# A change to a kernel

A Trainium2 kernel in raw Bass. Each change is traced through the code before it is run; then its result is given, and at the end why.

## The inputs

From the reference program:

~~~python
kernel_name = 'mk_flamingo_gated_d1_seqx_r4_2bcc33'
~~~

The reference program's inputs, by name, type and shape:

~~~text
x: float32 [8, 256, 512]
ctx_2048: float32 [8, 256, 512]
mask_Bx1x2048_fk1: float32 [8, 1, 512]
g_xattn: float32 [1]
g_ffn: float32 [1]
L0_xattn_Wq: float32 [256, 256]
L0_xattn_bq: float32 [256]
L0_xattn_Wk: float32 [256, 256]
L0_xattn_bk: float32 [256]
L0_xattn_Wv: float32 [256, 256]
L0_xattn_bv: float32 [256]
L0_ffn_Wr: float32 [32, 512]
L0_ffn_U: float32 [32, 512, 16]
L0_ffn_V: float32 [32, 16, 512]
L0_ffn_attr: float32 [32, 32]
L0_ffn_Wa: float32 [1, 32]
~~~

## The kernel

This version passes the check below. Parts that the changes do not touch are left out, as marked.

~~~python
import concourse.bass as bass
from concourse import mybir
from contextlib import ExitStack
F32 = mybir.dt.float32
F32R = mybir.dt.float32r
ALU = mybir.AluOpType
ACT = mybir.ActivationFunctionType
AX_X = mybir.AxisListType.X
B, C, T = 8, 256, 512
D = 16
HG = 4
NG = 4
NT = T // 128
NC = C // 128
UNITS = HG * NT
E_, R = 32, 16
WU_COLS = E_ + E_ * R
FHALF = WU_COLS // 2
S0 = (FHALF - E_) // R
NEG = -1000000.0
EPS = 1e-5
LOAD_DMAS = 6
SENT = -3.0e38
PICK = 3.0e38
def build(nc, x, ctx_, mask, mask_cols, g_x, g_f, wqT, wkT, wvT, bq, bk, bv, wu, v2, attr, wa, out):
    with ExitStack() as st_:
        def sb(name, shape, dt=F32):
            return st_.enter_context(nc.sbuf_tensor(name, shape, dt))
        def sem(name):
            return st_.enter_context(nc.semaphore(name))
        def scratch(name, shape):
            return nc.dram_tensor(name, shape, F32, kind="Internal").ap()
        q_parts = scratch("q_parts", (B * NC * 2 * 128, T))
        k_parts = scratch("k_parts", (B * NC * 3 * 128, T))
        q_mask_rows = scratch("q_mask_rows", (B * 4, T))
        k_mask_rows = scratch("k_mask_rows", (B * 4, T))
# ... lines 37 to 64 left out
        mask_bc = sb("mask_bc", [128, T])
        qf, kf = sb("qf", [128, T]), sb("kf", [128, T])
        q_hi, q_lo = sb("q_hi", [128, T], F32R), sb("q_lo", [128, T], F32R)
        k_hi, k_lo = sb("k_hi", [128, T], F32R), sb("k_lo", [128, T], F32R)
        qa = sb("qa", [128, NG, HG, T], F32R)
        ka = sb("ka", [128, NG, HG, T], F32R)
# ... lines 71 to 123 left out
        m8q_hi, m8q_lo, m8k_hi, m8k_lo = hT_hi[0:B], hT_lo[0:B], zT_hi[0:B], zT_lo[0:B]
        def bank(name):
            return st_.enter_context(nc.psum_tensor(name, [128, 512], F32))
# ... lines 127 to 133 left out
        zeroed_v, zeroed_p = sem("zeroed_v"), sem("zeroed_p")
# ... lines 135 to 142 left out
        wq_split, wk_split, wv_split, wu_split, v2_split = (
            sem(n) for n in ("wq_split", "wk_split", "wv_split", "wu_split", "v2_split"))
        mask_rows_stored = sem("mask_rows_stored")
        x_loaded = sem("x_loaded")
        ctx_loaded = sem("ctx_loaded")
        mask_loaded = sem("mask_loaded")
        parts_stored = sem("parts_stored")
        slot_loaded = [sem(f"slot_loaded{g}") for g in range(NG)]
        max_stored = sem("max_stored")
        max_loaded = [sem(f"max_loaded{g}") for g in range(NG)]
        xres_loaded = sem("xres_loaded")
        y_stored = sem("y_stored")
        q_proj, k_proj, v_proj = sem("q_proj"), sem("k_proj"), sem("v_proj")
# ... lines 156 to 164 left out
        q_biased, k_biased, q_hi_done, k_hi_done = (
            sem(n) for n in ("q_biased", "k_biased", "q_hi_done", "k_hi_done"))
# ... lines 167 to 178 left out
        q_masked, k_masked, q_split, k_split = (
            sem(n) for n in ("q_masked", "k_masked", "q_split", "k_split"))
        sm_ready, v_ready = sem("sm_ready"), sem("v_ready")
        def wait(eng, s, value):
            if isinstance(value, int) and value <= 0:
                return
            eng.wait_ge(s, value)
        idle = {}
        def wait_apart(eng, place, *waits):
            for s, value in waits:
                wait(eng, s, value)
            eng.memset(carrier[0:1, place:place + 1], 0.0)
        def low_part(eng, lo, full, hi, done):
            eng.tensor_tensor(lo, full, hi.bitcast(F32), ALU.subtract).then_inc(done, 1)
        def before(b, g):
            return (b, g - 1) if g else (b - 1, NG - 1)
        def ahead(b, g):
            return (b, g + 2) if g < 2 else (b + 1, g - 2)
        MAX_BANKS = [v % 3 for v in range(NG * UNITS - 1)] + [1]
        def max_bank_of(g, u):
            return max_bank[MAX_BANKS[g * UNITS + u]]
        def max_bank_age(g, u):
            v = g * UNITS + u
            return next(n for n in range(1, NG * UNITS) if MAX_BANKS[v - n] == MAX_BANKS[v])
        MAX_SHARE = ((1, 1, 1, 1, 2), (1, 1, 1, 1, 0), (1, 1, 1, 1, 1), (1, 1, 1, 1, 1),
                     (1, 1, 1, 1, 0), (1, 1, 1, 1, 1), (0, 1, 0, 0, 0), (1, 0, 0, 1, 0))
        assert sum(map(sum, MAX_SHARE)) == 2 * UNITS
        def max_share(b, g, s, i):
            places = [n for step in MAX_SHARE for n in step]
            place = (g % 2 * NT + s) * 5 + i
            first = sum(places[:place])
            for p in range(first, first + places[place]):
                yield *ahead(b, g // 2 * 2 + p // UNITS), p % UNITS
        def batches(eng, body, peeled=1):
            for b in range(peeled):
                body(b, b == 0, False, True)
            with eng.Fori(peeled, B - 2) as b:
                body(b, False, False, True)
            body(B - 2, False, False, False)
            body(B - 1, False, True, False)
        block = st_.enter_context(nc.Block())
        @block.sync
        def _(sp):
            def load_x(b):
                wait(sp, xn_split, b * 2)
                rows = x[bass.ds(b * C, C), :]
                sp.dma_start(x_sb[:], rows.rearrange("(c p) t -> p c t", p=128)).then_inc(x_loaded, 16)
            def load_ctx(b):
                wait(sp, ctx_split, b * 2)
                rows = ctx_[bass.ds(b * C, C), :]
                sp.dma_start(ctx_sb[:], rows.rearrange("(c p) t -> p c t", p=128))\
                  .then_inc(ctx_loaded, 16)
            def load_mask(b):
                wait(sp, q_masked, b * 2)
                wait(sp, k_masked, b * 2)
                row = mask[bass.ds(b, 1)].rearrange("b o t -> (b o t)").partition_broadcast(128)
                sp.dma_start(mask_bc[:], row).then_inc(mask_loaded, 16)
            def load_xres(h):
                wait(sp, xp_done, h)
                sp.dma_start(x_res[:], x[bass.ds(h * 128, 128), :]).then_inc(xres_loaded, 16)
            def store_k(b, ct):
                wait(sp, k_split, b * 2 + (ct + 1))
                rows = k_parts[bass.ds((b * NC + ct) * 384, 384), :].rearrange("(r p) t -> p r t", p=128)
                twice = k_hi[:].bitcast(F32).unsqueeze(1).to_broadcast([128, 2, T])
                sp.dma_start(rows[:, 0::2], twice).then_inc(parts_stored, 16)
                sp.dma_start(rows[:, 1], k_lo[:].bitcast(F32)).then_inc(parts_stored, 16)
            def store_q(b, ct):
                wait(sp, q_split, b * 2 + (ct + 1))
                rows = q_parts[bass.ds((b * NC + ct) * 256, 256), :].rearrange("(r p) t -> p r t", p=128)
                sp.dma_start(rows[:, 0], q_hi[:].bitcast(F32)).then_inc(parts_stored, 16)
                sp.dma_start(rows[:, 1], q_lo[:].bitcast(F32)).then_inc(parts_stored, 16)
            def load_slot(b, g):
                wait(sp, parts_stored, b * 128 + (g // 2 + 1) * 64)
                wait(sp, exp_logits, (b * NG + (g + 1 - NG)) * UNITS)
                if isinstance(b, int) and b == 0:
                    wait(sp, zeroed_v, g + 1)
                    wait(sp, zeroed_p, g + 1)
                for side, src, parts, starts in ((qa, q_parts, 2, (0, 0)), (ka, k_parts, 3, (0, 1))):
                    rows = src[bass.ds((b * NC + g // 2) * (parts * 128), parts * 128), :]\
                        .rearrange("(k h) t -> k h t", h=8)
                    heads = slice(g % 2 * HG, g % 2 * HG + HG)
                    for n, start in enumerate(starts):
                        sp.dma_start(side[n * 32:(n + 1) * 32, g].bitcast(F32),
                                     rows[start * D:start * D + 32, heads]).then_inc(slot_loaded[g], 16)
                for side, src in ((qa, q_mask_rows), (ka, k_mask_rows)):
                    rows = src[bass.ds(b * 4, 4), :].unsqueeze(1).to_broadcast([4, HG, T])
                    sp.dma_start(side[64:68, g].bitcast(F32), rows).then_inc(slot_loaded[g], 16)
            def max_to_rows(b, g):
                G = b * NG + g
                wait(sp, max_T_copied, G + 1)
                rows = max_rows[bass.ds(G * 32, 32), :]
                sp.dma_start(rows, neg_max_T[:].bitcast(F32)).then_inc(max_stored, 16)
                wait(sp, max_stored, (G + 1) * 16)
                sp.dma_start(qa[96:98, g].bitcast(F32),
                             rows.rearrange("(h j tt) t -> h j (tt t)", h=2, j=HG)).then_inc(max_loaded[g], 16)
            def store_y(h):
                wait(sp, y_done, h + 1)
                sp.dma_start(out[bass.ds(h * 128, 128), :], y[:]).then_inc(y_stored, 16)
            def load_weights(full, src, done):
                sp.dma_start(full, src.rearrange("(c p) o -> p c o", p=128)).then_inc(done, 16)
            load_x(0)
            load_ctx(0)
# ... lines 281 to 288 left out
            for dst, src in ((mcols[:], mask_cols), (gates[:, 0:1], g_x.partition_broadcast(128)),
                             (gates[:, 1:2], g_f.partition_broadcast(128)),
                             (attr_sb, attr.rearrange("s a -> (s a)").partition_broadcast(128)),
                             (wa_sb[:], wa.rearrange("o a -> (o a)").partition_broadcast(128))):
                sp.dma_start(dst, src).then_inc(small_consts, 16)
            load_weights(wu_sb, wu, wu_loaded)
            wait(sp, mask_step, 6)
            for r in range(4):
                sp.dma_start(q_mask_rows.rearrange("(b r) t -> b r t", r=4)[:, r, :],
                             (m8q_hi, m8q_lo)[r % 2].bitcast(F32)).then_inc(mask_rows_stored, 16)
                sp.dma_start(k_mask_rows.rearrange("(b r) t -> b r t", r=4)[:, r, :],
                             (m8k_hi, m8k_lo, m8k_lo, m8k_hi)[r].bitcast(F32)).then_inc(mask_rows_stored, 16)
            store_k(0, 0)
            store_q(0, 0)
            wait(sp, mask_rows_stored, 128)
            load_slot(0, 0)
            load_slot(0, 1)
            wait(sp, wq_split, 1)
            wait(sp, wk_split, 1)
            wait(sp, wv_split, 1)
            for k in range(NT):
                sp.dma_start(v2_sb[k], v2[k * 128:(k + 1) * 128, :]).then_inc(v2_loaded, 16)
# ... lines 311 to 318 left out
            max_to_rows(0, 0)
            def body(b, first, last, inputs_left):
                if not first:
                    load_slot(b, 3)
# ... lines 323 to 343 left out
                    store_q(b + 1, 1)
                    load_slot(b + 1, 2)
                    max_to_rows(b + 1, 0)
                if inputs_left:
                    load_mask(b + 2)
            batches(sp, body)
            store_y(B * 2 - 2)
            load_xres(B * 2 - 1)
            store_y(B * 2 - 1)
            sp.wait_ge(y_stored, B * NC * 16)
        @block.gpsimd
        def _(pool):
            idle[pool] = pool.alloc_register("pool_idle")
            pool.reg_mov(idle[pool], 0)
            for g in (0, 1):
                pool.memset(qa[64:96, g].bitcast(F32), 0.0).then_inc(zeroed_p, 1)
            pool.wait_ge(zeroed_p, 2)
            pool.memset(minus_half[:], -0.5).then_inc(ident_ready, 1)
# ... lines 362 to 368 left out
            def ln_x(b):
                wait(pool, mv_done, b * 2 + 2)
                wait(pool, xn_done, b * 2)
                pool.tensor_tensor(var_eps[:], mv[:, :, 1], eps_sb[:], ALU.add).then_inc(ln_step, 1)
                pool.tensor_tensor(neg_mean[:], mv[:, :, 0], minus_one[:], ALU.mult).then_inc(ln_step, 1)
                pool.wait_ge(ln_step, b * 4 + 2)
                pool.tensor_tensor(rstd[:], var_eps[:], minus_half[:], ALU.pow).then_inc(ln_step, 1)
                pool.wait_ge(ln_step, b * 4 + 3)
                pool.tensor_tensor(shift[:], neg_mean[:], rstd[:], ALU.mult).then_inc(ln_step, 1)
            def ln_xp(h):
                wait(pool, mv2_done, h + 1)
                wait(pool, h_done, h)
                pool.tensor_tensor(var_eps2[:], mv2[:, 1:2], eps_sb[:, 0:1], ALU.add).then_inc(ln2_step, 1)
                pool.tensor_tensor(neg_mean2[:], mv2[:, 0:1], minus_one[:, 0:1], ALU.mult).then_inc(ln2_step, 1)
                pool.wait_ge(ln2_step, h * 4 + 2)
                pool.tensor_tensor(rstd2[:], var_eps2[:], minus_half[:, 0:1], ALU.pow).then_inc(ln2_step, 1)
                pool.wait_ge(ln2_step, h * 4 + 3)
                pool.tensor_tensor(shift2[:], neg_mean2[:], rstd2[:], ALU.mult).then_inc(ln2_step, 1)
            def split_xn(b):
                wait(pool, q_proj, b * 2)
                for ct in range(NC):
                    pool.wait_ge(xn_hi_done, b * 2 + (ct + 1))
                    low_part(pool, xn_lo[:, ct], x_sb[:, ct], xn_hi[:, ct], xn_split)
            def split_ctx(b):
                for c in range(NC):
                    pool.wait_ge(ctx_hi_done, b * 2 + (c + 1))
                    low_part(pool, ctx_lo[:, c], ctx_sb[:, c], ctx_hi[:, c], ctx_split)
            def mask_q(b, ct):
                pool.wait_ge(q_biased, b * 2 + (ct + 1))
                pool.wait_ge(mask_loaded, b * 16 + 16)
                pool.tensor_tensor(qf[:], qf[:], mask_bc[:], ALU.mult).then_inc(q_masked, 1)
            def mask_k(b, ct):
                pool.wait_ge(k_biased, b * 2 + (ct + 1))
                pool.wait_ge(mask_loaded, b * 16 + 16)
                pool.tensor_tensor(kf[:], kf[:], mask_bc[:], ALU.mult).then_inc(k_masked, 1)
            def split_q(b, ct):
                pool.wait_ge(q_hi_done, b * 2 + (ct + 1))
                low_part(pool, q_lo[:], qf[:], q_hi[:], q_split)
            def split_k(b, ct):
                pool.wait_ge(k_hi_done, b * 2 + (ct + 1))
                low_part(pool, k_lo[:], kf[:], k_hi[:], k_split)
            def mask_columns(b):
                wait(pool, v_ready, b * NG)
                pool.tensor_tensor(carrier[0:1, 7:8], minus_half[0:1, 0:1], minus_half[0:1, 0:1], ALU.mult)
                pool.tensor_tensor(sm_cols[:], mcols[:, bass.ds(b * NT, NT)], ones[:], ALU.mult).then_inc(sm_ready, 1)
            def place_v(b, g):
                pool.wait_ge(v_biased_done, b * 2 + 2)
                if g == 0:
                    pool.wait_ge(sm_ready, b + 1)
                wait(pool, pv_step, (b * NG + (g + 1 - NG)) * NT)
                src = v_biased[:, :, g * HG * D:(g + 1) * HG * D].rearrange("p s (j d) -> p s j d", j=HG)
                sm = sm_cols[:].unsqueeze(2).unsqueeze(3).to_broadcast([128, NT, HG, D])
                pool.tensor_tensor(v_ext[:, g, :, :, 0:D], src, sm, ALU.mult).then_inc(v_ready, 1)
            ln_x(0)
            pool.wait_ge(wq_hi_done, 1)
            low_part(pool, wq_lo[:], wq_sb, wq_hi[:], wq_split)
            split_xn(0)
            pool.wait_ge(wv_hi_done, 1)
            low_part(pool, wv_lo[:], wv_sb, wv_hi[:], wv_split)
            mask_q(0, 0)
            split_q(0, 0)
            pool.wait_ge(q_split, 1)
            for g in (2, 3):
                pool.memset(qa[64:96, g].bitcast(F32), 0.0).then_inc(zeroed_p, 1)
            pool.wait_ge(zeroed_p, NG)
            mask_k(0, 1)
            split_k(0, 1)
            mask_q(0, 1)
# ... lines 437 to 447 left out
            ln_x(1)
            def body(b, first, last, inputs_left):
                place_v(b, NG - 1)
                if not last:
# ... lines 452 to 476 left out
        def _(act):
            def exp_unit(b, g, s, j):
                S = (b * NG + g) * NT + s
                if j == 0:
                    wait(act, pv_step, S - 1)
                act.wait_ge(exp_logits, S * HG + (j + 1))
                act.activation(probs[:, s % 2, j], exp_bank[j % 2][:], ACT.Exp).then_inc(exp_done, 1)
            def copy_max_T(b, g):
                G = b * NG + g
                act.wait_ge(max_T, G + 1)
                wait(act, max_stored, G * 16)
                act.activation(neg_max_T[:], bankB[0:2 * UNITS, 0:128], ACT.Copy).then_inc(max_T_copied, 1)
            def copy_pv(b, g):
                G = b * NG + g
                act.wait_ge(pv_step, G * NT + NT)
                wait(act, pv_T, G)
                act.activation(pv_sb[:], pv_bank[:], ACT.Copy).then_inc(pv_copied, 1)
            def normalise_x(b, ct):
                act.wait_ge(ln_step, b * 4 + 4)
                act.activation(x_sb[:, ct], x_sb[:, ct], ACT.Identity,
                               bias=shift[:, ct:ct + 1], scale=rstd[:, ct:ct + 1]).then_inc(xn_done, 1)
            def high_xn(b, ct):
                act.wait_ge(xn_done, b * 2 + (ct + 1))
                wait(act, q_proj, b * 2)
                act.activation(xn_hi[:, ct], x_sb[:, ct], ACT.Copy).then_inc(xn_hi_done, 1)
            def high_ctx(b, c):
                act.wait_ge(ctx_loaded, b * 16 + 16)
                wait(act, k_proj, b * 2)
                wait(act, v_proj, b * 2)
                act.activation(ctx_hi[:, c], ctx_sb[:, c], ACT.Copy).then_inc(ctx_hi_done, 1)
            def bias_q(b, ct):
                act.wait_ge(q_proj, b * 2 + (ct + 1))
                wait(act, parts_stored, (b * 2 + ct) * 64)
                act.activation(qf[:], bankB[:], ACT.Identity, bias=bq_sb[:, ct:ct + 1], scale=0.25)\
                   .then_inc(q_biased, 1)
            def bias_k(b, ct, bank=bankB):
                act.wait_ge(k_proj, b * 2 + (ct + 1))
                wait(act, parts_stored, (b * 2 + ct) * 64)
                act.activation(kf[:], bank[:], ACT.Identity, bias=bk_sb[:, ct:ct + 1])\
                   .then_inc(k_biased, 1)
            def high_q(b, ct):
                act.wait_ge(q_masked, b * 2 + (ct + 1))
                act.activation(q_hi[:], qf[:], ACT.Copy).then_inc(q_hi_done, 1)
            def high_k(b, ct):
                act.wait_ge(k_masked, b * 2 + (ct + 1))
                act.activation(k_hi[:], kf[:], ACT.Copy).then_inc(k_hi_done, 1)
            def normalise_xp(h):
                act.wait_ge(ln2_step, h * 4 + 4)
                wait(act, h_T, h)
                act.activation(h_sb[:], xp[:], ACT.Identity, bias=shift2[:], scale=rstd2[:]).then_inc(h_done, 1)
            def high_hT(h):
                act.wait_ge(h_T, h + 1)
                wait(act, ffn_in, h * 2)
                act.activation(hT_hi[:], bankA[:], ACT.Copy).then_inc(hT_hi_done, 1)
            def exp_scores(h):
                act.wait_ge(neg_top_done, h + 1)
                act.activation(escore[:], scores[:, 0:E_], ACT.Exp, bias=neg_top[:], accum_out=esum[:])\
                   .then_inc(escore_done, 1)
            def high_zT(h):
                act.wait_ge(z_T, h + 1)
                wait(act, ffn_out, h)
                act.activation(zT_hi[:], bankA[:], ACT.Copy).then_inc(zT_hi_done, 1)
            def high_weights(loaded, value, full, hi, done):
                act.wait_ge(loaded, value)
                act.activation(hi, full, ACT.Copy).then_inc(done, 1)
# ... lines 542 to 545 left out
            normalise_x(0, 0)
            normalise_x(0, 1)
            high_xn(0, 0)
            high_xn(0, 1)
            bias_k(0, 0, bankA)
            high_weights(v_consts, 32, wv_sb, wv_hi[:], wv_hi_done)
            high_k(0, 0)
            act.wait_ge(bq_scaled, 1)
            bias_q(0, 0)
            act.wait_ge(small_consts, 80)
            act.activation(tanh_g[:], gates[:], ACT.Tanh).then_inc(tanh_done, 1)
            high_q(0, 0)
            high_weights(wu_loaded, 16, wu_sb, wu_hi[:], wu_hi_done)
            act.wait_ge(aw_step, 2)
            act.activation(aw_th[:], aw_lin[:], ACT.Tanh, scale=0.5).then_inc(tanh_done, 1)
            bias_k(0, 1, bankA)
            bias_q(0, 1)
            high_k(0, 1)
# ... lines 564 to 568 left out
            copy_max_T(0, 0)
            def body(b, first, last, inputs_left):
                for g in range(NG):
                    late, half = b * 2 - 2 + g // 2, b * 2 - 1 + g // 2
# ... lines 573 to 602 left out
                                if s == 1 and j == 0 and ffn:
                                    high_hT(half)
                                if s == 1 and j == 1 and (g == 1 or not last):
                                    copy_max_T(*((b, 2) if g == 1 else (b + 1, 0)))
                                if s == 2 and j == 0 and ffn:
                                    exp_scores(half)
            batches(act, body, peeled=2)
            high_zT(B * 2 - 2)
            copy_pv(B - 1, NG - 1)
            normalise_xp(B * 2 - 1)
            high_hT(B * 2 - 1)
            exp_scores(B * 2 - 1)
            high_zT(B * 2 - 1)
        @block.vector
        def _(dve):
            idle[dve] = dve.alloc_register("dve_idle")
            dve.reg_mov(idle[dve], 0)
            def x_stats(b, ct):
                if ct == 0:
                    dve.wait_ge(x_loaded, b * 16 + 16)
                    wait(dve, xn_done, b * 2)
                dve.bn_stats(stats[:, ct], x_sb[:, ct]).then_inc(stats_done, 1)
            def x_mean_var(b):
                for ct in range(NC):
                    wait_apart(dve, ct, (stats_done, b * 2 + (ct + 1)))
                    dve.bn_aggr(mv[:, ct], stats[:, ct]).then_inc(mv_done, 1)
            def bias_v(b, i):
                dve.wait_ge(v_proj, b * 2 + (i + 1))
                wait(dve, v_ready, b * NG)
                dve.tensor_tensor(v_biased[:, 2 * i:2 * i + 2], (bankA, bankB)[i][:].rearrange("p (s c) -> p s c", s=2),
                                  bv_sb[:].unsqueeze(1).to_broadcast([128, 2, C]), ALU.add)\
                   .then_inc(v_biased_done, 1)
            def max_unit(b, g, u):
                U = (b * NG + g) * UNITS + u
                dve.wait_ge(max_logits, U + 1)
                if u == 0:
                    wait(dve, max_parts, b * NG + g - 1)
                dve.tensor_reduce(neg_max[:, g % 2, u:u + 1], max_bank_of(g, u)[:], AX_X, ALU.max, negate=True)\
                   .then_inc(max_done, 1)
            def split_max(b, g):
                G = b * NG + g
                dve.wait_ge(max_done, (G + 1) * UNITS)
                wait(dve, max_T, G)
                dve.tensor_copy(neg_max_parts[:, 0:UNITS], neg_max[:, g % 2]).then_inc(max_hi, 1)
                dve.wait_ge(max_hi, G + 1)
                dve.tensor_tensor(neg_max_parts[:, UNITS:], neg_max[:, g % 2],
                                  neg_max_parts[:, 0:UNITS].bitcast(F32), ALU.subtract).then_inc(max_parts, 1)
            def norm_attn(b, g):
                G = b * NG + g
                dve.wait_ge(pv_T, G + 1)
                src = (bankB, bankA)[g % 2][:].rearrange("p (s j e) -> p s j e", s=NT, j=HG)
                wait(dve, attn_normed, G)
                dve.reciprocal(rsum[:], src[:, :, :, D]).then_inc(norm_step, 1)
                dve.wait_ge(norm_step, G * 2 + 1)
                tm = tm_gate[:, bass.ds(b * NT, NT)].unsqueeze(2).to_broadcast([128, NT, HG])
                dve.tensor_tensor(rscale[:], rsum[:], tm, ALU.mult).then_inc(norm_step, 1)
                dve.wait_ge(norm_step, G * 2 + 2)
                if g % 2 == 0:
                    wait(dve, attn_back, b * 2 + g // 2)
                dst = attn_T[:, :, (g % 2) * 64:(g % 2) * 64 + 64].rearrange("p s (j d) -> p s j d", j=HG)
                dve.tensor_tensor(dst, src[:, :, :, 0:D],
                                  rscale[:].unsqueeze(3).to_broadcast([128, NT, HG, D]), ALU.mult)\
                   .then_inc(attn_normed, 1)
            def add_attn(h):
                dve.wait_ge(attn_back, h + 1)
                dve.wait_ge(xres_loaded, h * 16 + 16)
                wait(dve, h_done, h)
                wait(dve, y_done, h)
                dve.tensor_tensor(xp[:], bankA[:], x_res[:], ALU.add).then_inc(xp_done, 1)
            def xp_stats(h):
                dve.wait_ge(xp_done, h + 1)
                dve.bn_stats(stats2[:], xp[:]).then_inc(stats2_done, 1)
            def xp_mean_var(h):
                wait_apart(dve, 2, (stats2_done, h + 1))
                dve.bn_aggr(mv2[:], stats2[:]).then_inc(mv2_done, 1)
            def split_hT(h):
                dve.wait_ge(hT_hi_done, h + 1)
                dve.tensor_tensor(hT_lo[:], bankA[:], hT_hi[:].bitcast(F32), ALU.subtract).then_inc(hT_split, 1)
            def split_zT(h):
                dve.wait_ge(zT_hi_done, h + 1)
                dve.tensor_tensor(zT_lo[:], bankA[:], zT_hi[:].bitcast(F32), ALU.subtract).then_inc(zT_split, 1)
            ROUTER_STEPS = 10
            def router_wait(h, n):
                dve.wait_ge(router_step, h * ROUTER_STEPS + n)
            def pick(h, part):
# ... lines 688 to 696 left out
                if part == 2:
                    wait_apart(dve, 4, (router_step, h * ROUTER_STEPS + 3))
                    dve.match_replace(out=picked[:], in_to_replace=top2[:], in_values=scores[:],
                                      imm_value=PICK).then_inc(router_step, 1)
            def weigh(h, part):
                if part == 0:
                    router_wait(h, 4)
                    dve.wait_ge(escore_done, h + 1)
                    dve.scalar_tensor_tensor(epick[:], picked[:, 0:E_], PICK, escore[:], ALU.is_equal, ALU.mult,
                                             accum_out=epick_sum[:]).then_inc(router_step, 1)
                    router_wait(h, 5)
                    dve.scalar_tensor_tensor(eaw[:], epick[:], 1.0, aw[:], ALU.mult, ALU.mult,
                                             accum_out=eaw_sum[:])
                    dve.scalar_tensor_tensor(den[:], esum[:], 1e-8, epick_sum[:], ALU.mult, ALU.add)\
                       .then_inc(router_step, 1)
                if part == 1:
                    router_wait(h, 6)
                    dve.reciprocal(rden[:], den[:]).then_inc(router_step, 1)
                    router_wait(h, 7)
                    dve.tensor_scalar(gate_part[:], eaw_sum[:], rden[:], 0.2, ALU.mult, ALU.mult)\
                       .then_inc(router_step, 1)
                if part == 2:
                    router_wait(h, 8)
                    dve.tensor_scalar(wscale[:], gate_part[:], 0.9, rden[:], ALU.add, ALU.mult)\
                       .then_inc(router_step, 1)
                    router_wait(h, 9)
                    dve.tensor_scalar(gs[:], epick[:], wscale[:], tanh_g[:, 1:2], ALU.mult, ALU.mult)\
                       .then_inc(router_step, 1)
                if part == 3:
                    router_wait(h, 10)
                    wait(dve, z_T, h)
                    dve.wait_ge(ffn_in, h * 2 + 2)
                    dve.tensor_tensor(z[:, 0:S0 * R].rearrange("p (s r) -> p s r", r=R),
                                      bankA[:, E_:FHALF].rearrange("p (s r) -> p s r", r=R),
                                      gs[:, 0:S0].unsqueeze(2).to_broadcast([128, S0, R]), ALU.mult)\
                       .then_inc(z_done, 1)
                    dve.tensor_tensor(z[:, S0 * R:].rearrange("p (s r) -> p s r", r=R),
                                      bankB[:, 0:FHALF].rearrange("p (s r) -> p s r", r=R),
                                      gs[:, S0:].unsqueeze(2).to_broadcast([128, E_ - S0, R]), ALU.mult)\
                       .then_inc(z_done, 1)
            def add_ffn(h):
                dve.wait_ge(ffn_out, h + 1)
                wait(dve, y_stored, h * 16)
                dve.tensor_tensor(y[:], bankA[:], xp[:], ALU.add).then_inc(y_done, 1)
            dve.memset(ka[64:98, 0].bitcast(F32), 1.0).then_inc(zeroed_v, 1)
            for ct in range(NC):
                x_stats(0, ct)
# ... lines 744 to 749 left out
            dve.wait_ge(q_consts, 32)
            dve.tensor_scalar(bq_sb[:], bq_sb[:], 0.25, None, ALU.mult).then_inc(bq_scaled, 1)
            dve.wait_ge(mask_all_loaded, 16)
            dve.tensor_scalar(m8q, m8, NEG, None, ALU.mult).then_inc(mask_step, 1)
            dve.tensor_scalar(m8k, m8, -1.0, 1.0, ALU.mult, ALU.add).then_inc(mask_step, 1)
            dve.wait_ge(mask_step, 2)
            dve.tensor_copy(m8q_hi, m8q).then_inc(mask_step, 1)
            dve.tensor_copy(m8k_hi, m8k).then_inc(mask_step, 1)
            dve.wait_ge(mask_step, 4)
            dve.tensor_tensor(m8q_lo, m8q, m8q_hi.bitcast(F32), ALU.subtract).then_inc(mask_step, 1)
            dve.tensor_tensor(m8k_lo, m8k, m8k_hi.bitcast(F32), ALU.subtract).then_inc(mask_step, 1)
            dve.wait_ge(k_biased, 1)
            dve.wait_ge(mask_loaded, 16)
            dve.tensor_tensor(kf[:], kf[:], mask_bc[:], ALU.mult).then_inc(k_masked, 1)
            dve.memset(ka[64:98, 1].bitcast(F32), 1.0).then_inc(zeroed_v, 1)
            dve.wait_ge(k_hi_done, 1)
            low_part(dve, k_lo[:], kf[:], k_hi[:], k_split)
            dve.memset(scores[:], SENT)
            dve.memset(top2[:], SENT)
            dve.wait_ge(small_consts, 80)
            by_expert = "p (s a) -> p s a"
            dve.tensor_tensor(attr_wa.rearrange(by_expert, s=E_), attr_sb.rearrange(by_expert, s=E_),
                              wa_sb[:].unsqueeze(1).to_broadcast([128, E_, E_]), ALU.mult).then_inc(aw_step, 1)
            dve.wait_ge(aw_step, 1)
            dve.tensor_reduce(aw_lin[:], attr_wa.rearrange(by_expert, s=E_), AX_X, ALU.add).then_inc(aw_step, 1)
            dve.wait_ge(wu_hi_done, 1)
            low_part(dve, wu_lo[:], wu_sb, wu_hi[:], wu_split)
            for g in (2, 3):
                dve.memset(ka[64:98, g].bitcast(F32), 1.0).then_inc(zeroed_v, 1)
            dve.wait_ge(tanh_done, 2)
            dve.tensor_scalar(aw[:], aw_th[:], 0.5, 0.5, ALU.mult, ALU.add).then_inc(aw_step, 1)
            dve.tensor_scalar(tm_gate[:], mcols[:], tanh_g[:, 0:1], None, ALU.mult).then_inc(tm_gate_done, 1)
            for u in range(UNITS):
                max_unit(0, 0, u)
# ... lines 784 to 794 left out
            split_max(0, 1)
            def body(b, first, last, inputs_left):
                for g in range(NG):
                    late, half = b * 2 - 2 + g // 2, b * 2 - 1 + g // 2
# ... lines 799 to 839 left out
                                    weigh(half, 0)
                                if s == 2 and i == 3 and ffn:
                                    weigh(half, 1)
                                    weigh(half, 2)
                                if s == 3 and i == 0 and ffn:
                                    weigh(half, 3)
            batches(dve, body, peeled=2)
            norm_attn(B - 1, NG - 2)
            split_zT(B * 2 - 2)
            add_ffn(B * 2 - 2)
            norm_attn(B - 1, NG - 1)
            h = B * 2 - 1
            add_attn(h)
            xp_stats(h)
            xp_mean_var(h)
# ... lines 855 to 862 left out
        def _(pe):
            released = {"A": (z_done, 0), "B": (z_done, 0)}
            def take(name, s, value):
                wait(pe, *released[name])
                released[name] = (s, value)
            def product(dst, lhs, rhs, done):
                (lhs_hi, lhs_lo), (rhs_hi, rhs_lo) = lhs, rhs
                steps = [(a, r) for c in range(len(lhs_hi))
                         for a, r in ((lhs_hi[c], rhs_hi[c]), (lhs_hi[c], rhs_lo[c]), (lhs_lo[c], rhs_hi[c]))]
                for n, (a, r) in enumerate(steps):
                    mm = pe.matmul(dst, a, r, start=(n == 0), stop=(n == len(steps) - 1))
                if done is not None:
                    mm.then_inc(done, 1)
            def tiles(parts, count, cols=slice(None)):
                return [[t[:, c, cols] for c in range(count)] for t in parts]
            def column_tiles(parts):
                return [[t[:, k * 128:(k + 1) * 128] for k in range(NT)] for t in parts]
            def project_q(b, ct):
                pe.wait_ge(xn_split, b * 2 + 2)
                take("B", q_biased, b * 2 + (ct + 1))
                product(bankB[:], tiles((wq_hi, wq_lo), NC, slice(ct * 128, (ct + 1) * 128)),
                        tiles((xn_hi, xn_lo), NC), q_proj)
            def project_k(b, ct, name="B"):
                pe.wait_ge(ctx_split, b * 2 + 2)
                take(name, k_biased, b * 2 + (ct + 1))
                product((bankA if name == "A" else bankB)[:], tiles((wk_hi, wk_lo), NC, slice(ct * 128, (ct + 1) * 128)),
                        tiles((ctx_hi, ctx_lo), NC), k_proj)
            def project_v(b, i):
                take("AB"[i], v_biased_done, b * 2 + (i + 1))
                for s in range(2):
                    rows = slice((2 * i + s) * 128, (2 * i + s + 1) * 128)
                    product((bankA, bankB)[i][:, s * C:(s + 1) * C], tiles((ctx_hi, ctx_lo), NC, rows),
                            tiles((wv_hi, wv_lo), NC), v_proj if s else None)
            def max_unit(b, g, u):
                if u == 0:
                    pe.wait_ge(slot_loaded[g], b * (16 * LOAD_DMAS) + 16 * LOAD_DMAS)
                wait(pe, max_done, (b * NG + g) * UNITS + (u + 1 - max_bank_age(g, u)))
                j, tt = divmod(u, NT)
                pe.matmul(max_bank_of(g, u)[:], qa[0:96, g, j, tt * 128:(tt + 1) * 128], ka[0:96, g, j],
                          start=True, stop=True).then_inc(max_logits, 1)
            def exp_unit(b, g, s, j):
                if s == 0 and j == 0:
                    pe.wait_ge(max_loaded[g], b * 16 + 16)
                U = (b * NG + g) * UNITS + (s * HG + j)
                wait(pe, exp_done, U - 1)
                pe.matmul(exp_bank[j % 2][:], ka[0:98, g, j, s * 128:(s + 1) * 128], qa[0:98, g, j],
                          start=True, stop=True).then_inc(exp_logits, 1)
            def pv_half(b, g, s, half):
                G = b * NG + g
                if half == 0:
                    pe.wait_ge(exp_done, (G * NT + s + 1) * HG)
                    if s == 0:
                        pe.wait_ge(v_ready, G + 1)
                        wait(pe, pv_copied, G)
                cols = slice(half * (T // 2), (half + 1) * (T // 2))
                for j in range(HG):
                    mm = pe.matmul(pv_bank[32 * j:32 * j + 32, cols], v_ext[:, g, s, j], probs[:, s % 2, j, cols],
                                   start=(s == 0 and half == 0), stop=(s == NT - 1), skip_group_check=True)
                if half == 1:
                    mm.then_inc(pv_step, 1)
            def transpose_max(b, g):
                G = b * NG + g
                pe.wait_ge(max_parts, G + 1)
                take("B", max_T_copied, G + 1)
                pe.transpose(bankB[0:2 * UNITS, 0:128], neg_max_parts[:].bitcast(F32), ident[:]).then_inc(max_T, 1)
            def transpose4(dst, tiles, done):
                for k in range(NT):
                    mm = pe.transpose(dst[:, k * 128:(k + 1) * 128], tiles(k), ident[:])
                mm.then_inc(done, 1)
            def transpose_pv(b, g):
                G = b * NG + g
                pe.wait_ge(pv_copied, G + 1)
                take("BA"[g % 2], attn_normed, G + 1)
                transpose4((bankB, bankA)[g % 2], lambda k: pv_sb[:, k * 128:(k + 1) * 128], pv_T)
            def transpose_attn(h):
                pe.wait_ge(attn_normed, h * 2 + 2)
                take("A", xp_done, h + 1)
                transpose4(bankA, lambda k: attn_T[:, k], attn_back)
            def transpose_h(h):
                pe.wait_ge(h_done, h + 1)
                take("A", hT_split, h + 1)
                transpose4(bankA, lambda k: h_sb[:, k * 128:(k + 1) * 128], h_T)
            def ffn_first(h, n):
                if n == 0:
                    pe.wait_ge(hT_split, h + 1)
                take("AB"[n], z_done, h * 2 + n + 1)
                product((bankA, bankB)[n][:, 0:FHALF], column_tiles((hT_hi, hT_lo)),
                        tiles((wu_hi, wu_lo), NT, slice(n * FHALF, (n + 1) * FHALF)), ffn_in)
            def transpose_z(h):
                pe.wait_ge(z_done, h * 2 + 2)
                take("A", zT_split, h + 1)
                transpose4(bankA, lambda k: z[:, k * 128:(k + 1) * 128], z_T)
            def ffn_second(h):
                pe.wait_ge(zT_split, h + 1)
                take("A", y_done, h + 1)
                product(bankA[:], column_tiles((zT_hi, zT_lo)), tiles((v2_hi, v2_lo), NT), ffn_out)
# ... lines 959 to 964 left out
            for u in range(UNITS):
                max_unit(0, 0, u)
                if u == 6:
                    pe.wait_ge(wv_split, 1)
                    project_v(0, 0)
                if u == 9:
# ... lines 971 to 979 left out
            def body(b, first, last, inputs_left):
# ... lines 981 to 983 left out
                for g in range(NG):
                    late, half = b * 2 - 2 + g // 2, b * 2 - 1 + g // 2
                    even, ffn = g % 2 == 0, g >= 2 or not first
                    for s in range(NT):
                        def max_units(i):
                            if not (last and g >= 2):
                                for unit in max_share(b, g, s, i):
                                    max_unit(*unit)
# ... lines 992 to 997 left out
                            if even and s == 0 and i == 1 and not first:
                                transpose_z(late)
                            if even and s == 0 and i == 2:
                                transpose_max(b, g + 1)
                            if not even and s == 1 and i == 2 and ffn:
                                ffn_first(half, 0)
                        if even:
                            if s == 0 and not last:
                                project_k(b + 1, g // 2)
                            if s == 1 and ffn:
                                transpose_pv(*before(b, g))
                            if s == 2 and ffn:
                                transpose_attn(half)
# ... lines 1011 to 1023 left out
                            if s == 0 and (g == 1 or not last):
                                transpose_max(*((b, 2) if g == 1 else (b + 1, 0)))
                            if s == 1 and ffn:
                                ffn_first(half, 1)
                            if s == 3:
                                transpose_pv(*before(b, g))
            batches(pe, body)
            for half in range(2):
                pv_half(B - 1, NG - 1, NT - 1, half)
            transpose_z(B * 2 - 2)
            ffn_second(B * 2 - 2)
            transpose_pv(B - 1, NG - 1)
            h = B * 2 - 1
            transpose_attn(h)
            transpose_h(h)
            ffn_first(h, 0)
            ffn_first(h, 1)
            transpose_z(h)
            ffn_second(h)
def kernel(**inputs):
# ... lines 1044 to 1047 left out
    def column_tiles(v):
        return v.reshape(-1, 128).T
    def by_channel(v):
        return v.reshape(v.shape[:-1] + (NC, 128 // D, D)).swapaxes(-1, -2).reshape(v.shape)
# ... lines 1052 to 1071 left out
    for name, v in named.items():
        v = np.ascontiguousarray(v)
        arrays["in_" + name] = v
        aps.append(nc.dram_tensor("in_" + name, v.shape, mybir.dt.from_np(v.dtype), kind="ExternalInput").ap())
    out = nc.dram_tensor("out_0", (B * C, T), F32, kind="ExternalOutput").ap()
# ... lines 1077 to 1080 left out
~~~

## The check

Each version is built for the chip and then run in the instruction-level simulator with its race detector on. The run must end, and the outputs must be finite and agree with the reference within bounds. A version can fail by a data race, a semaphore race, a deadlock, NaN or inf, wrong values, a read of memory that it has not written, or a refusal by the build. The simulator fills memory that was never written with NaN and refuses most reads of bytes that still belong to an earlier tile.

## Change 1, to the kernel above

~~~diff
--- before.py
+++ after.py
@@ -247,22 +247,27 @@
                 rows = q_parts[bass.ds((b * NC + ct) * 256, 256), :].rearrange("(r p) t -> p r t", p=128)
                 sp.dma_start(rows[:, 0], q_hi[:].bitcast(F32)).then_inc(parts_stored, 16)
                 sp.dma_start(rows[:, 1], q_lo[:].bitcast(F32)).then_inc(parts_stored, 16)
-            def load_slot(b, g):
-                wait(sp, parts_stored, b * 128 + (g // 2 + 1) * 64)
+            def load_slot_side(b, g, side, src, parts, starts, mask_rows, stored):
                 wait(sp, exp_logits, (b * NG + (g + 1 - NG)) * UNITS)
                 if isinstance(b, int) and b == 0:
                     wait(sp, zeroed_v, g + 1)
                     wait(sp, zeroed_p, g + 1)
-                for side, src, parts, starts in ((qa, q_parts, 2, (0, 0)), (ka, k_parts, 3, (0, 1))):
-                    rows = src[bass.ds((b * NC + g // 2) * (parts * 128), parts * 128), :]\
-                        .rearrange("(k h) t -> k h t", h=8)
-                    heads = slice(g % 2 * HG, g % 2 * HG + HG)
-                    for n, start in enumerate(starts):
-                        sp.dma_start(side[n * 32:(n + 1) * 32, g].bitcast(F32),
-                                     rows[start * D:start * D + 32, heads]).then_inc(slot_loaded[g], 16)
-                for side, src in ((qa, q_mask_rows), (ka, k_mask_rows)):
-                    rows = src[bass.ds(b * 4, 4), :].unsqueeze(1).to_broadcast([4, HG, T])
-                    sp.dma_start(side[64:68, g].bitcast(F32), rows).then_inc(slot_loaded[g], 16)
+                rows = mask_rows[bass.ds(b * 4, 4), :].unsqueeze(1).to_broadcast([4, HG, T])
+                sp.dma_start(side[64:68, g].bitcast(F32), rows).then_inc(slot_loaded[g], 16)
+                wait(sp, parts_stored, b * 128 + (g // 2 * 64 + stored))
+                rows = src[bass.ds((b * NC + g // 2) * (parts * 128), parts * 128), :]\
+                    .rearrange("(k h) t -> k h t", h=8)
+                heads = slice(g % 2 * HG, g % 2 * HG + HG)
+                for n, start in enumerate(starts):
+                    sp.dma_start(side[n * 32:(n + 1) * 32, g].bitcast(F32),
+                                 rows[start * D:start * D + 32, heads]).then_inc(slot_loaded[g], 16)
+            def load_slot_k(b, g):
+                load_slot_side(b, g, ka, k_parts, 3, (0, 1), k_mask_rows, 32)
+            def load_slot_q(b, g):
+                load_slot_side(b, g, qa, q_parts, 2, (0, 0), q_mask_rows, 64)
+            def load_slot(b, g):
+                load_slot_k(b, g)
+                load_slot_q(b, g)
             def max_to_rows(b, g):
                 G = b * NG + g
                 wait(sp, max_T_copied, G + 1)
@@ -293,15 +298,19 @@
                 sp.dma_start(dst, src).then_inc(small_consts, 16)
             load_weights(wu_sb, wu, wu_loaded)
             wait(sp, mask_step, 6)
-            for r in range(4):
-                sp.dma_start(q_mask_rows.rearrange("(b r) t -> b r t", r=4)[:, r, :],
-                             (m8q_hi, m8q_lo)[r % 2].bitcast(F32)).then_inc(mask_rows_stored, 16)
-                sp.dma_start(k_mask_rows.rearrange("(b r) t -> b r t", r=4)[:, r, :],
-                             (m8k_hi, m8k_lo, m8k_lo, m8k_hi)[r].bitcast(F32)).then_inc(mask_rows_stored, 16)
+            rows = q_mask_rows.rearrange("(b r) t -> b r t", r=4)
+            for r, part in enumerate((m8q_hi, m8q_lo)):
+                sp.dma_start(rows[:, r::2], part.bitcast(F32).unsqueeze(1).to_broadcast([B, 2, T]))\
+                  .then_inc(mask_rows_stored, 16)
+            rows = k_mask_rows.rearrange("(b r) t -> b r t", r=4)
+            for dst, part in ((rows[:, 0::3], m8k_hi), (rows[:, 1:3], m8k_lo)):
+                sp.dma_start(dst, part.bitcast(F32).unsqueeze(1).to_broadcast([B, 2, T]))\
+                  .then_inc(mask_rows_stored, 16)
             store_k(0, 0)
+            wait(sp, mask_rows_stored, 64)
+            load_slot_k(0, 0)
             store_q(0, 0)
-            wait(sp, mask_rows_stored, 128)
-            load_slot(0, 0)
+            load_slot_q(0, 0)
             load_slot(0, 1)
             wait(sp, wq_split, 1)
             wait(sp, wk_split, 1)
@@ -347,8 +356,8 @@
                 if inputs_left:
                     load_mask(b + 2)
             batches(sp, body)
+            load_xres(B * 2 - 1)
             store_y(B * 2 - 2)
-            load_xres(B * 2 - 1)
             store_y(B * 2 - 1)
             sp.wait_ge(y_stored, B * NC * 16)
         @block.gpsimd
@@ -423,11 +432,11 @@
             pool.wait_ge(wq_hi_done, 1)
             low_part(pool, wq_lo[:], wq_sb, wq_hi[:], wq_split)
             split_xn(0)
+            mask_k(0, 0)
+            split_k(0, 0)
             pool.wait_ge(wv_hi_done, 1)
             low_part(pool, wv_lo[:], wv_sb, wv_hi[:], wv_split)
-            mask_q(0, 0)
-            split_q(0, 0)
-            pool.wait_ge(q_split, 1)
+            pool.wait_ge(wv_split, 1)
             for g in (2, 3):
                 pool.memset(qa[64:96, g].bitcast(F32), 0.0).then_inc(zeroed_p, 1)
             pool.wait_ge(zeroed_p, NG)
@@ -549,12 +558,12 @@
             high_xn(0, 1)
             bias_k(0, 0, bankA)
             high_weights(v_consts, 32, wv_sb, wv_hi[:], wv_hi_done)
-            high_k(0, 0)
             act.wait_ge(bq_scaled, 1)
             bias_q(0, 0)
+            high_k(0, 0)
+            high_q(0, 0)
             act.wait_ge(small_consts, 80)
             act.activation(tanh_g[:], gates[:], ACT.Tanh).then_inc(tanh_done, 1)
-            high_q(0, 0)
             high_weights(wu_loaded, 16, wu_sb, wu_hi[:], wu_hi_done)
             act.wait_ge(aw_step, 2)
             act.activation(aw_th[:], aw_lin[:], ACT.Tanh, scale=0.5).then_inc(tanh_done, 1)
@@ -606,8 +615,9 @@
                                     copy_max_T(*((b, 2) if g == 1 else (b + 1, 0)))
                                 if s == 2 and j == 0 and ffn:
                                     exp_scores(half)
+                                if s == 3 and j == 2 and g == 3 and last:
+                                    high_zT(half)
             batches(act, body, peeled=2)
-            high_zT(B * 2 - 2)
             copy_pv(B - 1, NG - 1)
             normalise_xp(B * 2 - 1)
             high_hT(B * 2 - 1)
@@ -758,12 +768,12 @@
             dve.wait_ge(mask_step, 4)
             dve.tensor_tensor(m8q_lo, m8q, m8q_hi.bitcast(F32), ALU.subtract).then_inc(mask_step, 1)
             dve.tensor_tensor(m8k_lo, m8k, m8k_hi.bitcast(F32), ALU.subtract).then_inc(mask_step, 1)
-            dve.wait_ge(k_biased, 1)
+            dve.memset(ka[64:98, 1].bitcast(F32), 1.0).then_inc(zeroed_v, 1)
+            dve.wait_ge(q_biased, 1)
             dve.wait_ge(mask_loaded, 16)
-            dve.tensor_tensor(kf[:], kf[:], mask_bc[:], ALU.mult).then_inc(k_masked, 1)
-            dve.memset(ka[64:98, 1].bitcast(F32), 1.0).then_inc(zeroed_v, 1)
-            dve.wait_ge(k_hi_done, 1)
-            low_part(dve, k_lo[:], kf[:], k_hi[:], k_split)
+            dve.tensor_tensor(qf[:], qf[:], mask_bc[:], ALU.mult).then_inc(q_masked, 1)
+            dve.wait_ge(q_hi_done, 1)
+            low_part(dve, q_lo[:], qf[:], q_hi[:], q_split)
             dve.memset(scores[:], SENT)
             dve.memset(top2[:], SENT)
             dve.wait_ge(small_consts, 80)
@@ -843,9 +853,10 @@
                                     weigh(half, 2)
                                 if s == 3 and i == 0 and ffn:
                                     weigh(half, 3)
+                                if s == 3 and i == 3 and g == 3 and last:
+                                    split_zT(half)
             batches(dve, body, peeled=2)
             norm_attn(B - 1, NG - 2)
-            split_zT(B * 2 - 2)
             add_ffn(B * 2 - 2)
             norm_attn(B - 1, NG - 1)
             h = B * 2 - 1
@@ -1001,6 +1012,8 @@
                                 transpose_max(b, g + 1)
                             if not even and s == 1 and i == 2 and ffn:
                                 ffn_first(half, 0)
+                            if s == 3 and i == 1 and g == 3 and last:
+                                transpose_z(half)
                         if even:
                             if s == 0 and not last:
                                 project_k(b + 1, g // 2)
@@ -1027,11 +1040,11 @@
                                 ffn_first(half, 1)
                             if s == 3:
                                 transpose_pv(*before(b, g))
+                            if s == 3 and g == 3 and last:
+                                ffn_second(half)
             batches(pe, body)
             for half in range(2):
                 pv_half(B - 1, NG - 1, NT - 1, half)
-            transpose_z(B * 2 - 2)
-            ffn_second(B * 2 - 2)
             transpose_pv(B - 1, NG - 1)
             h = B * 2 - 1
             transpose_attn(h)
~~~

### Trace

1. The hunks, in the diff's order.
- `load_slot` becomes `load_slot_side` with `load_slot_k` and `load_slot_q`. It touches `qa`, `ka`, `q_parts`, `k_parts`, the mask rows, `slot_loaded[g]`, and the thresholds on `parts_stored`.
- Eight mask-row stores become four; the wait on `mask_rows_stored` goes from 128 to 64, and `load_slot_k(0, 0)` moves ahead of `store_q(0, 0)`.
- In the tail, `load_xres(B * 2 - 1)` goes ahead of `store_y(B * 2 - 2)`.
- Pool masks and splits k(0,0) instead of q(0,0), and waits on `wv_split` before the memsets of `qa` slots 2 and 3.
- Act reorders `high_k`, `bias_q`, `high_q`; `high_zT(14)` moves into the last batch.
- DVE masks and splits q(0,0), its memset of `ka` slot 1 comes earlier, and `split_zT(14)` moves into the last batch.
- PE moves `transpose_z(14)` and `ffn_second(14)` into the last batch (bank A).

2. Mask rows. For q, `rows[:, r::2]` gives hi to rows 0 and 2 and lo to rows 1 and 3, as `(m8q_hi, m8q_lo)[r % 2]` did. For k, `rows[:, 0::3]` is rows 0 and 3 with hi, and `rows[:, 1:3]` is rows 1 and 2 with lo, as in the old tuple. Each destination is [8, 2, 512] and each broadcast source is [8, 2, 512]. Destination rows are disjoint, and a source may repeat. Four DMAs of 16 make 64, so the wait of 64 is the full count. Both mask sources are complete at `wait(sp, mask_step, 6)`.

3. Slot contents and counts. One k call issues one mask DMA and two part DMAs, and one q call issues the same, so six DMAs reach 96, which is `16 * LOAD_DMAS`. The mask DMA writes partitions 64:68 before the parts wait. Could it overtake the zeroing memset, or a reader of the old slot? Each side call first waits on `exp_logits`, and for batch 0 on `zeroed_v` and `zeroed_p` at g + 1; both waits precede the mask DMA.

4. `parts_stored` in the start-up. `store_k(0, 0)` issues two DMAs, total 32. `load_slot_k(0, 0)` waits for 0 + 0 + 32 while only those two have been issued, because `store_q(0, 0)` follows it. So 32 can be met only by both k stores. `load_slot_q(0, 0)` waits for 64, all four. `load_slot(0, 1)` then asks for 32 and 64, both already reached on the same queue.

5. `parts_stored` in the loop. The printed order is `store_q(b + 1, 1)`, then `load_slot(b + 1, 2)`. Take b = 0. Earlier groups total 128 for batch 0 and 64 for batch 1's ct 0, so the base is 192. ct 1 adds two k stores and two q stores and ends at 256. `load_slot(1, 2)` calls `load_slot_k(1, 2)`, which waits for 1 * 128 + (64 + 32) = 224. By then `store_q(1, 1)` has been issued, so its two increments of 16 go to the same semaphore.
Do the k stores necessarily supply the 32? The value 224 can equally come from both q stores, or from any mix of the four DMAs' partial increments. The old wait was 1 * 128 + 2 * 64 = 256, which needed all four.

6. Does anything on SP before that wait prove that the k stores landed? `store_q` waits only on `q_split`. `q_split` follows `q_hi_done`, `q_masked` and `q_biased`; `bias_q(1, 1)` waits for `parts_stored` at (1 * 2 + 1) * 64 = 192, which covers ct 0 only. `bias_k(1, 1)` waits for the same 192. The `exp_logits` wait in `load_slot_side` concerns batch 0's slot 2, and the `max_stored` wait concerns another scratch tensor. The place of `store_k(b + 1, 1)` is in SP lines 323-343, which are left out. If it came after this point, the passing code's wait for 256 in `load_slot(1, 2)` could not be met, because SP issues in order; so it precedes, and no printed wait confirms it before the q stores.

7. Does sharing SP's queue order the stores? The Trainium skill's DMA page says completion is not FIFO per issuing engine, and that two DMAs in flight on one semaphore can satisfy an earlier threshold with the later one's increments. Each store is also spread over up to 16 engines that finish separately. Past the wait, `load_slot_k` reads `k_parts` rows, so an unfinished k store would also be read unordered in DRAM. The later wait for 256 in `load_slot_q` comes after those reads are issued. A middle trip, b = 3, gives base 4 * 128 + 64 = 576, target 608, end 640: the same ambiguity. The last trip with `load_slot(b + 1, 2)`, b = 6, repeats it at 7 * 128 + 96 = 992.

8. Start-up swap of q and k. Pool's `mask_k(0, 0)` waits for `k_biased` 1 and `mask_loaded` 16; `split_k` waits for `k_hi_done` 1, from `high_k(0, 0)` after `bias_q(0, 0)`. That bias needs `q_proj` 1, hence `xn_split` 2 and `wq_split`, both issued on Pool before `mask_k`. DVE waits for `q_biased` 1, then `q_hi_done` 1, which Act reaches after `high_k`; `bq_scaled` comes earlier on DVE. No cycle shows in the printed lines. The later increment of `q_masked` by the other engine for ct 1 follows the `parts_stored` 64 wait in `bias_q`, so `q_masked` keeps its order; `k_masked` is raised by Pool both times.
The Pool memsets touch slots 2 and 3 of `qa`, whose loads wait for `zeroed_p`. DVE's earlier memset is still the second `zeroed_v` increment.

9. Tail. In the last batch b = 7, g = 3, so `half` = 14 - 1 + 1 = 14, the old `B * 2 - 2`. `transpose_z(14)` waits for `z_done` 30 from DVE's `weigh(14, 3)` at s = 3, i = 0. Act's `high_zT(14)` at j = 2 waits for `z_T` 15, and DVE's `split_zT(14)` at i = 3 waits for `zT_hi_done` 15. `transpose_pv(7, 2)` takes bank B; `ffn_second(14)` then takes A behind `zT_split` 15. `transpose_pv(7, 3)` takes A behind `y_done` 15, and `add_ffn(14)` comes before `norm_attn(7, 3)` on DVE. No cycle appears there. `load_xres(15)` waits for `xp_done` 15, after the last read of `x_res` for half 14.

10. Weighing. The mask rows, start-up and tail close. The fault in steps 5 to 7 lies in the wait itself: a threshold of 32 within a group of four outstanding DMAs on one semaphore can be met by different increments. The unordered read of `k_parts` follows from it. The earliest and most direct report expected is the semaphore race at a `load_slot_k` whose q stores are already issued. The remaining doubt is whether the detector treats one queue's DMAs as ordered.

Verdict before the run: it fails with a semaphore race (chance of passing: 27 in 100).

### Result

The version failed with a semaphore race.

~~~text
SemaphoreRace: SP (I-125) waits for semaphore $130 parts_stored >= 96, which can be met by SP (I-116) (incremented it to 80), SP (I-117) (incremented it to 96) and also by SP (I-119) (incremented it to 112), SP (I-120) (incremented it to 128): on hardware the wait may pass after either.
~~~

## Trying a fix

Steps 5 to 7 found it: `parts_stored >= 96` is likely `load_slot_k(0, 2)`, met by k stores at 80 and 96 or q stores at 112 and 128. Every `load_slot` needs the group's full 64; only `load_slot_k(0, 0)`, ahead of `store_q(0, 0)`, may keep 32.

~~~diff
--- before.py
+++ after.py
@@ -262,6 +262,6 @@
                     sp.dma_start(side[n * 32:(n + 1) * 32, g].bitcast(F32),
                                  rows[start * D:start * D + 32, heads]).then_inc(slot_loaded[g], 16)
-            def load_slot_k(b, g):
-                load_slot_side(b, g, ka, k_parts, 3, (0, 1), k_mask_rows, 32)
+            def load_slot_k(b, g, stored=64):
+                load_slot_side(b, g, ka, k_parts, 3, (0, 1), k_mask_rows, stored)
             def load_slot_q(b, g):
                 load_slot_side(b, g, qa, q_parts, 2, (0, 0), q_mask_rows, 64)
@@ -309,5 +309,5 @@
             store_k(0, 0)
             wait(sp, mask_rows_stored, 64)
-            load_slot_k(0, 0)
+            load_slot_k(0, 0, 32)
             store_q(0, 0)
             load_slot_q(0, 0)
~~~

Waiting for the full 64 makes all four stores of a group counted, and the next group's stores follow `bias_k` and `bias_q`, which wait for those same increments. The start-up wait for 32 stands before `store_q(0, 0)` is issued, so no q increment can meet it. No count changes and the old threshold returns, so a new deadlock is unlikely. A second fault in the start-up swap or the tail, hidden so far, is the main risk. Chance of passing: 87 in 100.

The patched version passed the check.

The run confirms that the full count removes the race and that nothing behind it failed (not run on a chip). It cures the fault but adds more order than needed: later k reads again wait for q stores, so that overlap is given up. "only `load_slot_k(0, 0)`" is too strict: `load_slot_k(0, 1)` follows `load_slot_q(0, 0)`'s wait for 64, so 32 was safe. The same holds for `load_slot_k(b, 3)` in the loop, since `load_slot_q(b, 2)` has by then waited for the full count. Placing the message at `load_slot_k(0, 2)`, and naming which of its increments are the k stores', guessed at left-out lines.

## Why change 1 failed

The deciding rule is on the Trainium skill's DMA page: two DMAs in flight on one semaphore can satisfy a threshold meant for the first, and stale data was observed that way on trn2. A chip run could thus read unfinished rows (not run). Before the change, `wait(sp, parts_stored, b * 128 + (g // 2 + 1) * 64)` protected both halves: it asked for the full total of the k and q stores up to that group, so no mix could meet it early.

The trace in hindsight. The forecast before the run was right, and steps 5 to 7 decided it. The trace worked the case at `load_slot_k(1, 2)`; the message reports the same pattern earlier, likely at a start-up `load_slot_k(0, 2)` whose call is in left-out lines. Step 6 inferred the place of `store_k(b + 1, 1)` from unprinted lines, with a stated reason. The result settles step 10's doubt for this wait: the checker does not treat the increments of one queue's DMAs on `parts_stored` as landing in order. The patched version's pass agrees with steps 8 and 9, which found no cycle in the start-up swap or the tail.

To carry over. When a change lowers a wait on a semaphore shared by several DMAs to a partial count, check whether DMAs not meant by it can supply the increments: those ordered neither after the wait nor after the increments that it counts. Waiting for the full issued total avoids that; a separate semaphore for each set of DMAs that is awaited apart, waited on for its own full total, would avoid it without tying one set to the other.
